# Interleaving the first weight composition with the first layer's prologue body on the tensor engine

A Trainium2 kernel in raw Bass, reviewed for correctness before it was run.

## The reference

~~~python
import numpy as np
import jax
import jax.numpy as jnp
def _softmax(x, axis=-1):
    return jax.nn.softmax(x, axis=axis)
def _gelu(x):
    return jax.nn.gelu(x, approximate=True)
def _silu(x):
    return jax.nn.silu(x)
def _sigmoid(x):
    return jax.nn.sigmoid(x)
def _layernorm(x, axis=-1, eps=1e-05):
    m = jnp.mean(x, axis=axis, keepdims=True)
    v = jnp.var(x, axis=axis, keepdims=True)
    return (x - m) / jnp.sqrt(v + eps)
def _scatter_add(tgt, idx, src, axis=0):
    return tgt.at[idx].add(src)
def _segment_sum(src, seg, n):
    return jax.ops.segment_sum(src, seg, n)
kernel_name = 'mk_prb_d2_jaxref_r8_4e878e'
def setup_inputs(seed: int=0):
    np.random.seed(seed)
    _w = jnp.asarray
    def _L0_attn_setup():
        import jax, jax.numpy as jnp
        import numpy as np
        B, T, D = (2, 256, 128)
        H = 16
        HD = D // H
        DL = 64
        NR = 64
        EPS = 1.1920929e-07
        def _rms_norm(x, w):
            ms = jnp.mean(jnp.square(x), axis=-1, keepdims=True)
            return x * jax.lax.rsqrt(ms + EPS) * w
        key = jax.random.key(seed)
        ks = jax.random.split(key, 10)
        s = 0.02
        return {'x': jax.random.normal(ks[0], (B, T, D), dtype=jnp.float32), 'W_DQ': jax.random.normal(ks[1], (DL, HD), dtype=jnp.float32) * s, 'W_UQ': jax.random.normal(ks[2], (HD, DL), dtype=jnp.float32) * s, 'W_DKV': jax.random.normal(ks[3], (2 * DL, HD), dtype=jnp.float32) * s, 'W_UKV': jax.random.normal(ks[4], (2 * HD, 2 * DL), dtype=jnp.float32) * s, 'W_QR': jax.random.normal(ks[5], (NR, HD), dtype=jnp.float32) * s, 'W_KR': jax.random.normal(ks[6], (NR, HD), dtype=jnp.float32) * s, 'W_O': jax.random.normal(ks[7], (HD, HD), dtype=jnp.float32) * s, 'q_norm_w': jnp.ones((HD,), dtype=jnp.float32), 'k_norm_w': jnp.ones((HD,), dtype=jnp.float32)}
    _L0_attn_in = _L0_attn_setup()
    def _L0_ffn_setup():
        import jax, jax.numpy as jnp
        import numpy as np
        DIM = 128
        def _reference_tuple_inner(x, W_r, W_k, W_v, mu_r, mu_k):
            B, T, C = x.shape
            x_prev = jnp.concatenate([jnp.zeros((B, 1, C), x.dtype), x[:, :-1, :]], axis=1)
            xr = mu_r * x + (1.0 - mu_r) * x_prev
            xk = mu_k * x + (1.0 - mu_k) * x_prev
            r = jax.nn.sigmoid(jnp.einsum('btc,dc->btd', xr, W_r))
            k = jnp.einsum('btc,dc->btd', xk, W_k)
            k_act = jnp.square(jax.nn.relu(k))
            out = r * jnp.einsum('btc,dc->btd', k_act, W_v)
            new_state = x[:, -1, :]
            return (out, new_state)
        key = jax.random.key(seed)
        ks = jax.random.split(key, 6)
        B, T, C = (8, 256, DIM)
        x = jax.random.normal(ks[0], (B, T, C), dtype=jnp.float32)
        s = 1.0 / np.sqrt(C)
        W_r = jax.random.uniform(ks[1], (C, C), jnp.float32, -s, s)
        W_k = jax.random.uniform(ks[2], (C, C), jnp.float32, -s, s)
        W_v = jax.random.uniform(ks[3], (C, C), jnp.float32, -s, s)
        mu_r = jax.random.uniform(ks[4], (C,), jnp.float32)
        mu_k = jax.random.uniform(ks[5], (C,), jnp.float32)
        return {'x': x, 'W_r': W_r, 'W_k': W_k, 'W_v': W_v, 'mu_r': mu_r, 'mu_k': mu_k}
    _L0_ffn_in = _L0_ffn_setup()
    def _L1_attn_setup():
        import jax, jax.numpy as jnp
        import numpy as np
        HEADS = 16
        PHI = (1.0 + np.sqrt(5.0)) / 2.0
        def phi_bias(L):
            pos = jnp.arange(L, dtype=jnp.float32) * PHI % 1.0
            dist = jnp.abs(pos[:, None] - pos[None, :])
            return jnp.log(jnp.exp(-dist) + 1e-08)
        key = jax.random.key(seed)
        k1, k2, k3, k4 = jax.random.split(key, 4)
        B, L, D = (2, 256, 128)
        x = jax.random.normal(k1, (B, L, D), dtype=jnp.float32)
        w_qkv = jax.random.normal(k2, (D, 3 * D), dtype=jnp.float32) * D ** (-0.5)
        w_proj = jax.random.normal(k3, (D, D), dtype=jnp.float32) * D ** (-0.5)
        b_proj = jax.random.normal(k4, (D,), dtype=jnp.float32) * 0.01
        return {'x': x, 'w_qkv': w_qkv, 'w_proj': w_proj, 'b_proj': b_proj}
    _L1_attn_in = _L1_attn_setup()
    def _L1_ffn_setup():
        import jax, jax.numpy as jnp
        import numpy as np
        TOP_K = 32
        TEMPERATURE = 1.0
        PARAM_SCALE = 0.02
        def _compose_weight(logits, A, B):
            vals, idx = jax.lax.top_k(logits, TOP_K)
            w = jax.nn.softmax(vals / TEMPERATURE)
            A_sel = A[idx]
            B_sel = B[idx]
            return jnp.einsum('k,kir,kro->io', w, A_sel, B_sel)
        key = jax.random.key(seed)
        ks = jax.random.split(key, 7)
        B, S, D, F, P, R = (2, 128, 128, 512, 32, 64)
        x = jax.random.normal(ks[0], (B, S, D), dtype=jnp.float32)
        fc1_A = jax.random.normal(ks[1], (P, D, R), dtype=jnp.float32) * PARAM_SCALE
        fc1_B = jax.random.normal(ks[2], (P, R, F), dtype=jnp.float32) * PARAM_SCALE
        fc2_A = jax.random.normal(ks[3], (P, F, R), dtype=jnp.float32) * PARAM_SCALE
        fc2_B = jax.random.normal(ks[4], (P, R, D), dtype=jnp.float32) * PARAM_SCALE
        fc1_logits = jax.random.normal(ks[5], (P,), dtype=jnp.float32)
        fc2_logits = jax.random.normal(ks[6], (P,), dtype=jnp.float32)
        return {'x': x, 'fc1_A': fc1_A, 'fc1_B': fc1_B, 'fc2_A': fc2_A, 'fc2_B': fc2_B, 'fc1_logits': fc1_logits, 'fc2_logits': fc2_logits}
    _L1_ffn_in = _L1_ffn_setup()
    _d = {'L0_attn_x': _L0_attn_in['x'], 'L0_attn_W_DQ': _L0_attn_in['W_DQ'], 'L0_attn_W_UQ': _L0_attn_in['W_UQ'], 'L0_attn_W_DKV': _L0_attn_in['W_DKV'], 'L0_attn_W_UKV': _L0_attn_in['W_UKV'], 'L0_attn_W_QR': _L0_attn_in['W_QR'], 'L0_attn_W_KR': _L0_attn_in['W_KR'], 'L0_attn_W_O': _L0_attn_in['W_O'], 'L0_attn_q_norm_w': _L0_attn_in['q_norm_w'], 'L0_attn_k_norm_w': _L0_attn_in['k_norm_w'], 'L0_ffn_W_r': _L0_ffn_in['W_r'], 'L0_ffn_W_k': _L0_ffn_in['W_k'], 'L0_ffn_W_v': _L0_ffn_in['W_v'], 'L0_ffn_mu_r': _L0_ffn_in['mu_r'], 'L0_ffn_mu_k': _L0_ffn_in['mu_k'], 'L1_attn_w_qkv': _L1_attn_in['w_qkv'], 'L1_attn_w_proj': _L1_attn_in['w_proj'], 'L1_attn_b_proj': _L1_attn_in['b_proj'], 'L1_ffn_fc1_A': _L1_ffn_in['fc1_A'], 'L1_ffn_fc1_B': _L1_ffn_in['fc1_B'], 'L1_ffn_fc2_A': _L1_ffn_in['fc2_A'], 'L1_ffn_fc2_B': _L1_ffn_in['fc2_B'], 'L1_ffn_fc1_logits': _L1_ffn_in['fc1_logits'], 'L1_ffn_fc2_logits': _L1_ffn_in['fc2_logits']}
    _x0 = _d['L0_attn_x']
    _d['L0_attn_x'] = jax.random.normal(jax.random.fold_in(jax.random.key(seed), 1), (16, 512, 128), dtype=_x0.dtype)
    del _x0
    return _d
def reference(L0_attn_x, L0_attn_W_DQ, L0_attn_W_UQ, L0_attn_W_DKV, L0_attn_W_UKV, L0_attn_W_QR, L0_attn_W_KR, L0_attn_W_O, L0_attn_q_norm_w, L0_attn_k_norm_w, L0_ffn_W_r, L0_ffn_W_k, L0_ffn_W_v, L0_ffn_mu_r, L0_ffn_mu_k, L1_attn_w_qkv, L1_attn_w_proj, L1_attn_b_proj, L1_ffn_fc1_A, L1_ffn_fc1_B, L1_ffn_fc2_A, L1_ffn_fc2_B, L1_ffn_fc1_logits, L1_ffn_fc2_logits):
    def _L0_attn_ref(x, W_DQ, W_UQ, W_DKV, W_UKV, W_QR, W_KR, W_O, q_norm_w, k_norm_w):
        import jax, jax.numpy as jnp
        import numpy as np
        B, T, D = (2, 256, 128)
        H = 16
        HD = D // H
        DL = 64
        NR = 64
        EPS = 1.1920929e-07
        def _rms_norm(x, w):
            ms = jnp.mean(jnp.square(x), axis=-1, keepdims=True)
            return x * jax.lax.rsqrt(ms + EPS) * w
        b, t, d = x.shape
        scale = HD ** (-0.5)
        xh = x.reshape(b, t, H, HD).transpose(0, 2, 1, 3)
        c_q = jnp.einsum('bhtd,ld->bhtl', xh, W_DQ)
        q_c = jnp.einsum('bhtl,dl->bhtd', c_q, W_UQ)
        q_c_norm = _rms_norm(q_c, q_norm_w)
        q_r = jnp.einsum('bhtd,rd->bhtr', q_c_norm, W_QR)
        q = jnp.concatenate([q_c_norm, q_r], axis=-1)
        c_kv = jnp.einsum('bhtd,ld->bhtl', xh, W_DKV)
        kv = jnp.einsum('bhtl,dl->bhtd', c_kv, W_UKV)
        k_c, v_c = (kv[..., :HD], kv[..., HD:])
        k_c_norm = _rms_norm(k_c, k_norm_w)
        k_r = jnp.einsum('bhtd,rd->bhtr', xh, W_KR)
        k = jnp.concatenate([k_c_norm, k_r], axis=-1)
        scores = jnp.einsum('bhqd,bhkd->bhqk', q, k) * scale
        causal = jnp.triu(jnp.full((t, t), -jnp.inf, dtype=scores.dtype), k=1)
        attn = jax.nn.softmax(scores + causal, axis=-1)
        ctx = jnp.einsum('bhqk,bhkd->bhqd', attn, v_c)
        out = jnp.einsum('bhtd,od->bhto', ctx, W_O)
        return out.transpose(0, 2, 1, 3).reshape(b, t, d)
    def _L0_ffn_ref(x, W_r, W_k, W_v, mu_r, mu_k):
        import jax, jax.numpy as jnp
        import numpy as np
        DIM = 128
        def _reference_tuple_inner(x, W_r, W_k, W_v, mu_r, mu_k):
            B, T, C = x.shape
            x_prev = jnp.concatenate([jnp.zeros((B, 1, C), x.dtype), x[:, :-1, :]], axis=1)
            xr = mu_r * x + (1.0 - mu_r) * x_prev
            xk = mu_k * x + (1.0 - mu_k) * x_prev
            r = jax.nn.sigmoid(jnp.einsum('btc,dc->btd', xr, W_r))
            k = jnp.einsum('btc,dc->btd', xk, W_k)
            k_act = jnp.square(jax.nn.relu(k))
            out = r * jnp.einsum('btc,dc->btd', k_act, W_v)
            new_state = x[:, -1, :]
            return (out, new_state)
        return _reference_tuple_inner(x, W_r, W_k, W_v, mu_r, mu_k)[0]
    def _L1_attn_ref(x, w_qkv, w_proj, b_proj):
        import jax, jax.numpy as jnp
        import numpy as np
        HEADS = 16
        PHI = (1.0 + np.sqrt(5.0)) / 2.0
        def phi_bias(L):
            pos = jnp.arange(L, dtype=jnp.float32) * PHI % 1.0
            dist = jnp.abs(pos[:, None] - pos[None, :])
            return jnp.log(jnp.exp(-dist) + 1e-08)
        B, L, D = x.shape
        H = HEADS
        Dh = D // H
        scale = Dh ** (-0.5)
        qkv = (x @ w_qkv).reshape(B, L, 3, H, Dh)
        q = jnp.transpose(qkv[:, :, 0], (0, 2, 1, 3))
        k = jnp.transpose(qkv[:, :, 1], (0, 2, 1, 3))
        v = jnp.transpose(qkv[:, :, 2], (0, 2, 1, 3))
        attn = jnp.einsum('bhid,bhjd->bhij', q, k) * scale
        attn = attn + phi_bias(L)[None, None]
        attn = jax.nn.softmax(attn, axis=-1)
        out = jnp.einsum('bhij,bhjd->bhid', attn, v)
        out = jnp.transpose(out, (0, 2, 1, 3)).reshape(B, L, D)
        return out @ w_proj + b_proj
    def _L1_ffn_ref(x, fc1_A, fc1_B, fc2_A, fc2_B, fc1_logits, fc2_logits):
        import jax, jax.numpy as jnp
        import numpy as np
        TOP_K = 32
        TEMPERATURE = 1.0
        PARAM_SCALE = 0.02
        def _compose_weight(logits, A, B):
            vals, idx = jax.lax.top_k(logits, TOP_K)
            w = jax.nn.softmax(vals / TEMPERATURE)
            A_sel = A[idx]
            B_sel = B[idx]
            return jnp.einsum('k,kir,kro->io', w, A_sel, B_sel)
        W1 = _compose_weight(fc1_logits, fc1_A, fc1_B)
        W2 = _compose_weight(fc2_logits, fc2_A, fc2_B)
        h = jax.nn.gelu(jnp.einsum('bsd,df->bsf', x, W1))
        return jnp.einsum('bsf,fd->bsd', h, W2)
    x = L0_attn_x
    xn = _layernorm(x, axis=-1)
    x = x + _L0_attn_ref(xn, L0_attn_W_DQ, L0_attn_W_UQ, L0_attn_W_DKV, L0_attn_W_UKV, L0_attn_W_QR, L0_attn_W_KR, L0_attn_W_O, L0_attn_q_norm_w, L0_attn_k_norm_w) + _L0_ffn_ref(xn, L0_ffn_W_r, L0_ffn_W_k, L0_ffn_W_v, L0_ffn_mu_r, L0_ffn_mu_k)
    xn = _layernorm(x, axis=-1)
    x = x + _L1_attn_ref(xn, L1_attn_w_qkv, L1_attn_w_proj, L1_attn_b_proj) + _L1_ffn_ref(xn, L1_ffn_fc1_A, L1_ffn_fc1_B, L1_ffn_fc2_A, L1_ffn_fc2_B, L1_ffn_fc1_logits, L1_ffn_fc2_logits)
    return x
_drawn_inputs = setup_inputs
def setup_inputs(seed=0):
    import zlib
    import numpy as np
    out = dict(_drawn_inputs(seed))
    spreads = {'L0_attn_q_norm_w': (1.0, 0.6), 'L0_attn_k_norm_w': (1.0, 0.6)}
    factors = {'L0_attn_W_DQ': 8.0,
     'L0_attn_W_UQ': 8.0,
     'L0_attn_W_DKV': 8.0,
     'L0_attn_W_UKV': 8.0,
     'L0_attn_W_QR': 8.0,
     'L0_attn_W_KR': 8.0,
     'L0_attn_W_O': 8.0,
     'L0_ffn_W_r': 3.145,
     'L0_ffn_mu_r': 6.176,
     'L1_attn_b_proj': 37.015,
     'L1_ffn_fc1_A': 8.0,
     'L1_ffn_fc1_B': 8.0,
     'L1_ffn_fc2_A': 8.0,
     'L1_ffn_fc2_B': 8.0,
     'L1_ffn_fc1_logits': 8.0,
     'L1_ffn_fc2_logits': 8.0,
     'L1_attn_w_qkv': 3.125,
     'L1_attn_w_proj': 3.155}
    for name, (base, spread) in spreads.items():
        noise = np.random.default_rng([zlib.crc32(name.encode()), seed]).standard_normal(out[name].shape)
        drawn = base * np.exp(spread * noise) if base else spread * noise
        out[name] = jnp.asarray(drawn.astype(out[name].dtype))
    for name, factor in factors.items():
        out[name] = (out[name] * factor).astype(out[name].dtype)
    return out
~~~

## The kernel before

This version passed the check below.

Parts that the change does not touch are left out, as marked.

~~~python
from contextlib import ExitStack
from itertools import zip_longest
import concourse.bass as bass
from concourse import mybir
F32 = mybir.dt.float32
BF16 = mybir.dt.bfloat16
ALU = mybir.AluOpType
ACT = mybir.ActivationFunctionType
AX_X = mybir.AxisListType.X
P = 128
NB, T, D = 16, 512, 128
H, HD = 16, 8
NT = T // P
G = 4
NG = H // G
FF = 512
NF = FF // P
PRIM, RANK = 32, 64
NC = PRIM * RANK // P
VW = 32
SCALE = float(HD) ** -0.5
LN_EPS = 1e-5
RMS_EPS = 1.1920929e-07
NEG = -1e30
GELU_C, GELU_K = 0.7978845608028654, 0.044715
Q_PARTS = (0, 0, 1, 0, 1, 2)
K_PARTS = (0, 1, 0, 2, 1, 0)
TERMS = len(Q_PARTS)
POOL_HEADS = (1, 2, 1, 2)
MROW = 96
KROWS = MROW + 2
FIRST, LAST = -2, NB
STEADY, PAIRS = 2, 6
PACKS = {
    0: (((0, 0),), ((2, 0), (2, 1)), ((0, 1),), ((1, 0), (3, 0)), ((0, 2),), ((1, 1), (3, 1)), ((0, 3),),
        ((2, 2), (2, 3)), ((1, 2), (3, 2)), ((1, 3), (3, 3))),
    1: tuple(((kt, j),) for kt in range(NT) for j in range(G)),
}
TILES = [[(p, pack, tile) for p, pack in enumerate(PACKS[layer]) for tile in pack] for layer in range(2)]
PACK_ROWS = len(PACKS[0])
EXPS = [len(PACKS[layer]) for layer in range(2)]
def place(layer, kt, j):
    if layer == 1:
        return G * kt + j, 0, T
    width = T - P * kt
    row, column = {0: (j, 0), 1: (G + j, 0), 3: (G + j, T - P), 2: (2 * G + j // 2, 2 * P * (j % 2))}[kt]
    return row, column, width
WORK_USES = {
    0: {"OT0": (2, 0, -1), "MT0": (4, 0, 0), "FR": (6, 0, 1), "FK": (8, 0, 1), "FV": (12, 1, 1),
        "XT": (16, 0, 2), "OT1": (18, 0, -1), "MT1": (20, 0, 0), "PJ0": (22, 0, 2), "PJ1": (25, 0, 2),
        "PJ2": (28, 0, 2), "PJ3": (31, 0, 2), "OT2": (34, 0, 0), "MT2": (36, 0, 0), "FT": (40, 0, 1),
        "QT": (47, 0, 2), "OT3": (50, 0, 0), "MT3": (52, 0, 1), "KT": (55, 0, 2)},
    1: {"OT0": (2, 0, -1), "MT0": (4, 0, 0), "H0": (6, 0, 1), "H1": (10, 0, 1), "H2": (14, 0, 1),
        "OT1": (18, 0, -1), "MT1": (20, 0, 0), "XT": (21, 0, 2), "H3": (22, 0, 1), "AT": (26, 0, -1),
        "PR": (28, 1, -1), "VP": (32, 0, 1), "OT2": (34, 0, 0), "MT2": (36, 0, 0), "QT": (40, 0, 2),
        "KT": (44, 0, 2), "OT3": (49, 0, 0), "MT3": (51, 0, 1), "Y": (53, 5, 1)},
}
OTHER_WORK = {
    0: {"MIX": (1, 1), "LN": (6, 2), "NORM": (12, 2), "SQUARE": (33, 2), "MEAN": (35, 2), "ROOT": (40, 2),
        "SCALE_QK": (43, 2), "VALUES": (17, 1), "POST": (20, -1)},
    1: {"LN": (6, 2), "NORM": (13, 2)},
}
USES = [sorted(((n, use[2]) for n, use in WORK_USES[layer].items()), key=lambda n: WORK_USES[layer][n[0]][0])
        for layer in range(2)]
class Body:
    def __init__(self, layer, number, i=None):
        self.layer, self.number, self.i = layer, number, i
        self.beside = None
    def has(self, off):
        return 0 <= self.number + off < NB
    def parity(self, off):
        return (self.number + off) % 2
    def due(self, name, slot):
        at = {**WORK_USES[self.layer], **OTHER_WORK[self.layer]}[name]
        return at[0] == slot and self.has(at[-1])
    def out(self, name, slot, more=0):
        at, later, off = WORK_USES[self.layer][name]
        return at + later + more == slot and self.has(off)
    def after(self, name, slot, later):
        at, off = OTHER_WORK[self.layer][name]
        return at + later == slot and self.has(off)
    def count(self, per, extra=0, off=0):
        fixed = per * (self.number + off) + extra
        return fixed if self.i is None else self.i * (2 * per) + fixed
    def use(self, name):
        table = USES[self.layer]
        before = sum(1 for n in range(FIRST, self.number) for _, off in table if 0 <= n + off < NB)
        for n, off in table:
            if n == name:
                break
            before += self.has(off)
        return before if self.i is None else self.i * (2 * len(table)) + before
    def other_layers_uses(self, name):
        other = self.beside
        slot = WORK_USES[self.layer][name][0] + (other.layer == 0)
        table = USES[other.layer]
        before = sum(1 for n in range(FIRST, other.number) for _, off in table if 0 <= n + off < NB)
        return before + sum(1 for n, off in table if WORK_USES[other.layer][n][0] < slot and other.has(off))
def run(body):
    for _ in body:
        pass
def run_first_layer(eng, body):
    for n in range(FIRST + 1, STEADY):
        run(body(Body(0, n)))
    with eng.Fori(0, PAIRS) as i:
        for n in (STEADY, STEADY + 1):
            run(body(Body(0, n, i)))
    for n in range(STEADY + 2 * PAIRS, LAST - 1):
        run(body(Body(0, n)))
def run_both_layers(body, n):
    old, new = Body(0, LAST - 1 + n), Body(1, FIRST + n)
    old.beside, new.beside = new, old
    for _ in zip_longest(body(old), body(new)):
        pass
def run_second_layer(eng, body):
    for n in range(FIRST + 2, STEADY):
        run(body(Body(1, n)))
    with eng.Fori(0, PAIRS) as i:
        for n in (STEADY, STEADY + 1):
            run(body(Body(1, n, i)))
    for n in range(STEADY + 2 * PAIRS, LAST + 1):
        run(body(Body(1, n)))
def wait(eng, sem, value):
    if not isinstance(value, int) or value > 0:
        eng.wait_ge(sem, value)
def wait_apart(eng, sem, value, passed):
    if not isinstance(value, int):
        eng.wait_ge(sem, value)
        eng.sem_inc(passed, 1)
    elif value > 0:
        eng.wait_ge(sem, value)
def build(nc, a, out):
    x_in = a["L0_attn_x"]
    x1_dram = nc.dram_tensor("x1_between_layers", (NB, T, D), F32).ap()
    parts_dram = nc.dram_tensor("parts_scratch", (2, 3, P, T), BF16).ap()
    x_src = {0: x_in, 1: x1_dram}
    x_dst = {0: x1_dram, 1: out}
    with ExitStack() as ctx:
        def sb(name, shape, dt=F32):
            return ctx.enter_context(nc.sbuf_tensor(name, shape, dt))
        def sem(name):
            return ctx.enter_context(nc.semaphore(name))
        s1 = ctx.enter_context(nc.psum_tensor("scores_for_max", [P, NT, T], F32))
        st = ctx.enter_context(nc.psum_tensor("scores_transposed", [P, 2, T], F32))
        acc = ctx.enter_context(nc.psum_tensor("pv_acc", [P, T], F32))
        work = ctx.enter_context(nc.psum_tensor("work", [P, T], F32))
        stacks = sb("stacks", [P, 2, 2, H * T], BF16)
        qs = [stacks[:, p, 0, :].rearrange("p (h n) -> p h n", h=H) for p in range(2)]
        ks = [stacks[:, p, 1, :].rearrange("p (h n) -> p h n", h=H) for p in range(2)]
        probs = sb("probs", [P, 2 * PACK_ROWS, T])
        vals = sb("vals", [P, 2, NT, H, VW])
        big = sb("big", [P, NT, 512])
        parts = sb("parts", [P, 2, 3, T], BF16)
        xnT = sb("xnT", [P, 2, T + 1])
        x_tile = sb("x_tile", [P, NT, D])
        xn = sb("xn", [P, NT, D])
        x_res = sb("x_res", [P, NT, D])
        x_new = sb("x_new", [P, NT, D])
        att = sb("att", [P, NT, H * HD])
        attT = sb("attT", [P, T])
        accS = sb("accS", [P, T])
        ffn = sb("ffn", [P, 2, NT, D])
        rest = sb("rest", [P, 2, T])
        fa = sb("fa", [P, T])
        fb = sb("fb", [P, T])
        fc = sb("fc", [P, T])
        fd = sb("fd", [P, T])
        stats = sb("stats", [P, NT, 6])
# ... lines 169 to 193 left out
        small = sb("small", [P, 8, HD])
        ukv_v = sb("ukv_v", [HD, P])
        rep = sb("rep", [P, 7, H, HD])
        lall = sb("lall", [P, 2, PRIM])
        lcol = sb("lcol", [P, 2, NC])
        lst = sb("lst", [P, 2, 4])
        setup_in = sem("setup_in")
        later_in = sem("later_in")
        ones_in = sem("ones_in")
        compose_in = [sem(f"compose_in{i}") for i in range(4)]
        setup_dve = sem("setup_dve")
        setup_act = sem("setup_act")
        setup_pe = sem("setup_pe")
        setup_pool = sem("setup_pool")
        rep_chain = sem("rep_chain")
        passed = sem("passed")
        ready = sem("ready")
        S = []
        for layer in range(2):
            S.append({n: sem(f"{n}_{layer}") for n in (
                "x_loaded", "res_loaded", "parts_stored", "stack_loaded", "mrow_loaded", "x_stored",
                "work_full", "work_taken",
                "st_ready", "s1_ready", "pv_done",
                "exp_done", "acc_taken", "sq_done", "tanh_done", "part0_done", "part1_done", "root_done",
                "vals_done",
                "red_done", "msplit", "ln", "xn_done", "mix_done", "rms", "rest_done",
                "rec", "gelu", "hidden_done", "emul_dve",
                "part2_done", "post",
                "pow_ln", "kact_done", "masked", "emul_pool", "k_done")})
        block = ctx.enter_context(nc.Block())
        ENGINES = 5
        SETUP_LOADS, LATER_LOADS = 19, 9
        def border(eng, n):
            eng.drain().then_inc(ready, 1)
            eng.wait_ge(ready, ENGINES * n)
        stage_b1 = probs[:, 0:NC].rearrange("p a n -> p (a n)")
        stage_a1 = vals[:, 0].rearrange("p a b n -> p (a b n)")
        stage_b2 = vals[:, 1].rearrange("p a b n -> p (a b n)")
        stage_a2 = stacks[:, 0].rearrange("p s n -> p (s n)").bitcast(F32)
        @block.sync
        def _(sp):
            loads = [
                (small[0:64, 0, :], a["L0_attn_W_DQ"]), (small[0:64, 1, :], a["W_UQ_T"]),
                (small[:, 2, :], a["L0_attn_W_DKV"]), (small[:, 3, :], a["W_UKV_K_T"]),
                (small[0:64, 4, :], a["L0_attn_W_KR"]), (small[0:64, 5, :], a["L0_attn_W_QR"]),
                (ukv_v[:], a["L0_attn_W_UKV"][HD:2 * HD, :]), (small[0:HD, 6, :], a["W_O_T"]),
                (ident[:], a["ident"]), (causal[:], a["causal"]), (blocks[:], a["blocks"]),
                (normw[:, 0, :], a["L0_attn_q_norm_w"].unsqueeze(0).broadcast_to([P, HD])),
                (normw[:, 1, :], a["L0_attn_k_norm_w"].unsqueeze(0).broadcast_to([P, HD])),
                (lall[:, 0, :], a["L1_ffn_fc1_logits"].unsqueeze(0).broadcast_to([P, PRIM])),
                (lall[:, 1, :], a["L1_ffn_fc2_logits"].unsqueeze(0).broadcast_to([P, PRIM])),
            ]
            for dst, src in loads:
                sp.dma_start(dst, src).then_inc(setup_in, 16)
            for l, name in enumerate(("L1_ffn_fc1_logits", "L1_ffn_fc2_logits")):
                pairs = a[name].rearrange("(c two) -> two c", two=2)
                for two in range(2):
                    sp.dma_start(lcol[64 * two:64 * two + 64, l, :],
                                 pairs[two:two + 1, :].broadcast_to([64, NC]),
                                 allow_slow_non_contiguous=True).then_inc(setup_in, 16)
            def body(B):
                s, layer = S[B.layer], B.layer
                def load_stack(side):
                    wait_apart(sp, s["parts_stored"], B.count(32, 32, 1), passed)
                    wait_apart(sp, s["st_ready"], B.count(NG * EXPS[layer], 0), passed)
                    dst = (qs, ks)[side][B.parity(1)]
                    for t, part in enumerate((Q_PARTS, K_PARTS)[side]):
                        sp.dma_start(dst[8 * t:8 * t + 8, :, :],
                                     parts_dram[side, part].rearrange("(h d) n -> d h n", d=HD)
                                     ).then_inc(s["stack_loaded"], 16)
                for u in range(NG):
                    if u == 0 and B.has(2):
                        wait_apart(sp, s["xn_done"], B.count(NT, 0, 2), passed)
                        sp.dma_start(x_tile[:], x_src[layer][B.count(1, 2)].rearrange("(t p) f -> p t f", p=P)
                                     ).then_inc(s["x_loaded"], 16)
                    if u == 0 and B.has(-1):
                        wait_apart(sp, s["post"], B.count(2, 0, -1), passed)
                        sp.dma_start(x_res[:], x_src[layer][B.count(1, -1)].rearrange("(t p) f -> p t f", p=P)
                                     ).then_inc(s["res_loaded"], 16)
                    off = (u + 1) // NG
                    nu = (u + 1) % NG
                    if B.has(off):
                        wait_apart(sp, s["work_taken"], B.use(f"MT{u}") + 1, passed)
                        for part in range(2):
                            sp.dma_start(
                                qs[B.parity(off)][MROW + part:MROW + part + 1, G * nu:G * nu + G, :]
                                .rearrange("p j (x n) -> p (j x) n", n=P),
                                mT[16 * part:16 * part + 16, :]).then_inc(s["mrow_loaded"], 16)
                    if u == 0 and B.has(1):
                        load_stack(0)
                        load_stack(1)
                    if u == 1 and B.has(-1):
                        wait_apart(sp, s["post"], B.count(2, 2, -1), passed)
                        sp.dma_start(x_dst[layer][B.count(1, -1)].rearrange("(t p) f -> p t f", p=P),
                                     x_new[:]).then_inc(s["x_stored"], 16)
                    if u == 3 and B.has(2):
                        wait_apart(sp, s["stack_loaded"], B.count(2 * TERMS * 16, 0, 2), passed)
                        for side in range(2):
                            wait_apart(sp, s["part2_done"], B.count(2, side + 1, 2), passed)
                            sp.dma_start(parts_dram[side].rearrange("a f n -> f a n"), parts[:, side]
                                         ).then_inc(s["parts_stored"], 16)
                    yield
            run(body(Body(0, FIRST)))
            sp.wait_ge(setup_pool, 3)
            sp.dma_start(stacks[MROW:KROWS, 0, 1, :], stacks[MROW:KROWS, 1, 1, :]).then_inc(ones_in, 16)
            sp.wait_ge(ones_in, 16)
            border(sp, 1)
            run_first_layer(sp, body)
            old = S[0]
            sp.wait_ge(old["xn_done"], NT * NB)
            sp.wait_ge(old["x_stored"], 16 * (LAST - 2))
            sp.wait_ge(old["stack_loaded"], 2 * TERMS * 16 * NB)
            run_both_layers(body, 0)
            sp.wait_ge(old["st_ready"], NG * EXPS[0] * NB)
            run_both_layers(body, 1)
            sp.wait_ge(old["x_stored"], 16 * NB)
            border(sp, 2)
            run_second_layer(sp, body)
            sp.wait_ge(S[1]["x_stored"], 16 * NB)
            border(sp, 3)
        @block.tensor
        def _(pe):
            mm, tr = nc.tensor.matmul, nc.tensor.transpose
            pe.wait_ge(setup_dve, 2)
            mm(work[:, 0:HD], ukv_v[:], small[0:HD, 6, :], start=True, stop=True).then_inc(setup_pe, 1)
            mm(s1[:, 0, 0:P], rep[0:64, 0].rearrange("p h d -> p (h d)"), rep[0:64, 1].rearrange("p h d -> p (h d)"),
               start=True, stop=True)
            mm(s1[:, 0, P:2 * P], rep[:, 2].rearrange("p h d -> p (h d)"), rep[:, 3].rearrange("p h d -> p (h d)"),
               start=True, stop=True)
            mm(s1[:, 0, 2 * P:3 * P], rep[0:64, 4].rearrange("p h d -> p (h d)"),
               rep[0:64, 5].rearrange("p h d -> p (h d)"), start=True, stop=True)
            pe.wait_ge(setup_dve, 3)
            mm(s1[:, 0, 3 * P:4 * P], rep[:, 2].rearrange("p h d -> p (h d)"), rep[:, 6].rearrange("p h d -> p (h d)"),
               start=True, stop=True).then_inc(setup_pe, 1)
            def compose():
                pe.wait_ge(setup_dve, 6)
                pe.wait_ge(compose_in[1], 16)
                for c in range(NC):
                    last = mm(st[:, 0, :], stage_a1[:, P * c:P * c + P], stage_b1[:, FF * c:FF * c + FF],
                              start=(c == 0), stop=(c == NC - 1))
                last.then_inc(setup_pe, 1)
                run(body(Body(0, FIRST)))
                pe.wait_ge(setup_dve, 7)
                pe.wait_ge(compose_in[2], 16)
                for f in range(NF):
                    for c in range(NC):
                        last = mm(st[:, 1, P * f:P * f + P], stage_a2[:, FF * c + P * f:FF * c + P * f + P],
                                  stage_b2[:, P * c:P * c + P], start=(c == 0), stop=(c == NC - 1))
                last.then_inc(setup_pe, 1)
            def body(B):
                s, layer = S[B.layer], B.layer
                def claim(name):
                    wait(pe, s["work_taken"], B.use(name))
                    if B.beside:
                        wait(pe, S[B.beside.layer]["work_taken"], B.other_layers_uses(name))
                def taken_out(name):
                    pe.wait_ge(s["work_taken"], B.use(name) + 1)
                def pv(off, pu, kt):
                    if layer == 0:
                        pe.wait_ge(s["masked"], B.count(NG * NT, pu * NT + kt + 1, off))
                    else:
                        pe.wait_ge(s["emul_pool"], B.count(NG * NT, pu * NT + kt + 1, off))
                        if kt == NT - 1:
                            pe.wait_ge(s["emul_dve"], B.count(NG, pu + 1, off))
                    if kt == 0:
                        wait(pe, s["acc_taken"], B.count(NG, pu, off))
                        if pu == 0 and layer == 0:
                            pe.wait_ge(s["vals_done"], B.count(1, 1, off))
                    q0 = P * kt if layer == 0 else 0
                    for j in range(G):
                        row, column, width = place(layer, kt, j)
                        row += PACK_ROWS * (pu % 2) if layer == 0 else 0
                        last = mm(acc[32 * j:32 * j + 32, q0:T], vals[:, B.parity(off), kt, G * pu + j, :],
                                  probs[:, row, column:column + width], start=(kt == 0), stop=(kt == NT - 1),
                                  skip_group_check=True)
                    last.then_inc(s["pv_done"], 1)
                def scores_t(u, i):
                    number, pack, (kt, j) = TILES[layer][i]
                    if i == 0:
                        pe.wait_ge(s["mrow_loaded"], B.count(NG * 32, 32 * u + 32))
                    if (kt, j) == pack[0]:
                        wait(pe, s["exp_done"], B.count(NG * EXPS[layer], EXPS[layer] * u + number - 1))
                    q0 = P * kt if layer == 0 else 0
                    column = place(layer, kt, j)[1]
                    h, p = G * u + j, B.parity(0)
                    last = mm(st[:, number % 2, column:column + T - q0], ks[p][0:KROWS, h, P * kt:P * kt + P],
                              qs[p][0:KROWS, h, q0:T], start=True, stop=True)
                    if (kt, j) == pack[-1]:
                        last.then_inc(s["st_ready"], 1)
                def scores_max(off, su, jh, qt):
                    if su == 0 and jh == 0 and qt == 0:
                        pe.wait_ge(s["stack_loaded"], B.count(2 * TERMS * 16, 2 * TERMS * 16, off))
                    wait(pe, s["red_done"], B.count(64, 16 * su + 4 * jh + qt - 3, off))
                    h, p = G * su + jh, B.parity(off)
                    k1 = P * (qt + 1) if layer == 0 else T
                    last = mm(s1[:, qt, 0:k1], qs[p][0:MROW, h, P * qt:P * qt + P], ks[p][0:MROW, h, 0:k1],
                              start=True, stop=(layer == 1))
                    if layer == 0:
                        last = mm(s1[:, qt, P * qt:k1], identb[:], causalb[:], start=False, stop=True)
                    last.then_inc(s["s1_ready"], 1)
                def other(slot):
                    u, full = slot // 16, s["work_full"]
                    oo, ou = (-1, u + 2) if u < 2 else (0, u - 2)
                    mo, mu_ = (u + 1) // NG, (u + 1) % NG
                    if B.due(f"OT{u}", slot):
                        claim(f"OT{u}")
                        pe.wait_ge(s["acc_taken"], B.count(NG, ou + 1, oo))
                        for qt in range(NT):
                            last = tr(work[:, P * qt:P * qt + P], accS[:, P * qt:P * qt + P], ident[:])
                        last.then_inc(full, 1)
                    if B.due(f"MT{u}", slot):
                        claim(f"MT{u}")
                        pe.wait_ge(s["msplit"], B.count(2 * NG, 2 * mu_ + 2, mo))
                        tr(work[0:2 * G * NT, 0:P // 2].bitcast(BF16), msp[:].rearrange("p a b -> p (a b)"),
                           identb[:]).then_inc(full, 1)
                    if B.due("XT", slot):
                        claim("XT")
                        pe.wait_ge(s["xn_done"], B.count(NT, NT, 2))
                        for t in range(NT):
                            last = tr(work[:, P * t:P * t + P], xn[:, t, :], ident[:])
                        last.then_inc(full, 1)
                    if layer == 0:
                        for n, name in enumerate(("FR", "FK")):
                            if B.due(name, slot):
                                claim(name)
                                pe.wait_ge(s["mix_done"], B.count(4, 2 * n + 2, 1))
                                mm(work[:], wrkv[:, n, :], (fa, fb)[n][:], start=True, stop=True).then_inc(full, 1)
                        if B.due("FV", slot):
                            claim("FV")
                            pe.wait_ge(s["kact_done"], B.count(1, 1, 1))
                            mm(work[:], wrkv[:, 2, :], fd[:], start=True, stop=True).then_inc(full, 1)
                        for t in range(NT):
                            if B.due(f"PJ{t}", slot):
                                claim(f"PJ{t}")
                                if t == 0:
                                    taken_out("XT")
                                mm(work[:], xnT[:, B.parity(2), 1 + P * t:1 + P * t + P],
                                   wcat[:].rearrange("p a n -> p (a n)"), start=True, stop=True).then_inc(full, 1)
                        if B.due("FT", slot):
                            claim("FT")
                            taken_out("FV")
                            for t in range(NT):
                                last = tr(work[:, P * t:P * t + P], fa[:, P * t:P * t + P], ident[:])
                            last.then_inc(full, 1)
                        for side, name in enumerate(("QT", "KT")):
                            if B.due(name, slot):
                                claim(name)
                                if side == 0:
                                    pe.wait_ge(s["rms"], B.count(4, 4, 2))
                                else:
                                    pe.wait_ge(s["k_done"], B.count(2, 2, 2))
                                for t in range(NT):
                                    last = tr(work[:, P * t:P * t + P], big[:, t, P * side:P * side + P], ident[:])
                                last.then_inc(full, 1)
                    else:
                        for f in range(NF):
                            if B.due(f"H{f}", slot):
                                claim(f"H{f}")
                                mm(work[:], w1[:, P * f:P * f + P], xnT[:, B.parity(1), 1:T + 1],
                                   start=True, stop=True).then_inc(full, 1)
                        if B.due("AT", slot):
                            claim("AT")
                            taken_out("OT1")
                            for t in range(NT):
                                last = tr(work[:, P * t:P * t + P], att[:, t, :], ident[:])
                            last.then_inc(full, 1)
                        if B.due("PR", slot):
                            claim("PR")
                            taken_out("AT")
                            for t in range(NT):
                                last = mm(work[:, P * t:P * t + P], attT[:, P * t:P * t + P], wproj[:],
                                          start=True, stop=True)
                            last.then_inc(full, 1)
                        if B.due("VP", slot):
                            claim("VP")
                            for t in range(NT):
                                last = mm(work[:, P * t:P * t + P],
# ... lines 471 to 473 left out
                        for t in range(NT):
                            if B.out("Y", slot, t - WORK_USES[1]["Y"][1]):
# ... lines 476 to 481 left out
                                if t == NT - 1:
                                    last.then_inc(full, 1)
                        for side, name in enumerate(("QT", "KT")):
                            if B.due(name, slot):
                                claim(name)
# ... lines 487 to 513 left out
        def _(act):
# ... lines 515 to 523 left out
            def load_for_compose(n):
                stage, name = compose_loads[n]
                act.dma_start(stage.rearrange("p (c n) -> p c n", c=NC),
                              a[name].rearrange("(c p) n -> p c n", p=P)).then_inc(compose_in[n], 16)
            act.wait_ge(setup_in, 16 * SETUP_LOADS)
            load_for_compose(0)
# ... lines 530 to 533 left out
            load_for_compose(3)
            act.wait_ge(setup_dve, 4)
            for l in range(2):
                fn(lall[:, l, :], lall[:, l, :], ACT.Exp, bias=lst[:, l, 1:2], accum_out=lst[:, l, 2:3])
                fn(lcol[:, l, :], lcol[:, l, :], ACT.Exp, bias=lst[:, l, 1:2]).then_inc(setup_act, 1)
            def body(B):
# ... lines 540 to 543 left out
                def other(slot):
# ... lines 545 to 550 left out
                    if B.out("XT", slot):
                        filled("XT")
                        fn(xnT[:, B.parity(2), 1:T + 1], work[:], ACT.Copy).then_inc(taken, 1)
                    for side, name in enumerate(("QT", "KT")):
                        if B.out(name, slot):
                            first_part(side)
# ... lines 557 to 619 left out
                for u in range(NG):
                    for kt in range(NT):
                        for j in range(G):
# ... lines 623 to 639 left out
                            yield
            run(body(Body(0, FIRST)))
            border(act, 1)
            run_first_layer(act, body)
# ... lines 644 to 651 left out
        def _(dve):
            v = nc.vector
            dve.wait_ge(setup_in, 16 * SETUP_LOADS)
            v.tensor_copy(causalb[:], causal[:])
            v.tensor_copy(identb[:], ident[:]).then_inc(setup_dve, 1)
            for n in range(6):
                rows = P if n in (2, 3) else 64
                last = v.tensor_copy(rep[0:rows, n], small[0:rows, n, :].unsqueeze(1).broadcast_to([rows, H, HD]))
            last.then_inc(setup_dve, 1)
            dve.wait_ge(setup_pe, 1)
            v.tensor_copy(rep[:, 6], work[:, 0:HD].unsqueeze(1).broadcast_to([P, H, HD])).then_inc(setup_dve, 1)
            for l in range(2):
                last = v.reduce_max(lst[:, l, 0:1], lall[:, l, :], AX_X)
            last.then_inc(rep_chain, 1)
            dve.wait_ge(rep_chain, 1)
            for l in range(2):
                last = v.tensor_scalar(lst[:, l, 1:2], lst[:, l, 0:1], -1.0, None, ALU.mult)
            last.then_inc(setup_dve, 1)
            dve.wait_ge(setup_act, 2)
            for l in range(2):
# ... lines 672 to 684 left out
            v.tensor_tensor(other_map, other_map, normw[:, 0, :].unsqueeze(1).broadcast_to([P, H, HD]), ALU.mult)
            v.memset(xnT[:, :, 0:1], 0.0).then_inc(setup_dve, 1)
            def weigh(l):
                dve.wait_ge(compose_in[3 * l], 16)
                rows = (stage_a1, stage_b2)[l].rearrange("p (c n) -> p c n", c=NC)
                v.tensor_tensor(rows, rows, lcol[:, l, :].unsqueeze(2).broadcast_to([P, NC, P]),
                                ALU.mult).then_inc(setup_dve, 1)
            def rest_of_setup():
                weigh(1)
# ... lines 694 to 703 left out
            def body(B):
# ... lines 705 to 722 left out
                def other(slot):
# ... lines 724 to 745 left out
                    if B.due("NORM", slot):
                        dve.wait_ge(s["pow_ln"], B.count(1, 1, 2))
                        for t in range(NT):
                            v.tensor_scalar(xn[:, t, :], x_tile[:, t, :], mv[:, t, 0:1], rstd[:, t:t + 1],
                                            ALU.subtract, ALU.mult).then_inc(s["xn_done"], 1)
                    for side, name in enumerate(("QT", "KT")):
                        if B.out(name, slot, 1):
                            leave_rest(side)
                        if layer == 1 and B.out(name, slot, 3):
                            third_part(side)
                    if layer == 0:
                        if B.due("MIX", slot):
                            xt = xnT[:, B.parity(1), :]
                            for n, mix in enumerate((fa, fb)):
                                link(v.tensor_scalar(mix[:], xt[:, 1:T + 1], mu[:, n:n + 1], None, ALU.mult),
                                     "mix_done", 4, 2 * n + 1, 1)
# ... lines 762 to 838 left out
            weigh(0)
            run(body(Body(0, FIRST)))
            rest_of_setup()
            border(dve, 1)
            run_first_layer(dve, body)
            dve.wait_ge(S[0]["part2_done"], 2 * NB)
            run_both_layers(body, 0)
            dve.wait_ge(S[0]["work_taken"], Body(0, LAST).use("OT0"))
            run_both_layers(body, 1)
            border(dve, 2)
# ... lines 849 to 851 left out
        def _(pool):
# ... lines 853 to 865 left out
            def body(B):
# ... lines 867 to 871 left out
                def other(slot):
# ... lines 873 to 875 left out
                    if layer == 0:
# ... lines 877 to 887 left out
                        if B.after("SCALE_QK", slot, 1):
# ... lines 889 to 894 left out
                            g.tensor_tensor(k, k, big[:, :, 2 * P:3 * P], ALU.add).then_inc(s["k_done"], 1)
                        for side, name in enumerate(("QT", "KT")):
                            if B.out(name, slot, 3):
                                third_part(side)
                def mask(off, u, kt):
                    exps = max(n for n, pack in enumerate(PACKS[0]) if (kt, G - 1) in pack) + 1
                    wait_apart(pool, s["exp_done"], B.count(NG * EXPS[0], EXPS[0] * u + exps, off), passed)
                    row, column, width = place(0, kt, 0)
# ... lines 903 to 909 left out
                for u in range(NG):
                    for kt in range(NT):
# ... lines 912 to 923 left out
                        for j in range(G):
                            other(16 * u + 4 * kt + j)
                            yield
            run(body(Body(0, FIRST)))
            rest_of_setup()
            border(pool, 1)
# ... lines 930 to 935 left out
def kernel(**inputs):
# ... lines 937 to 951 left out
    send["mu_k"] = f["L0_ffn_mu_k"].reshape(P, 1)
    send["fc1_A_T"] = f["L1_ffn_fc1_A"].transpose(0, 2, 1).reshape(NC * P, D)
    send["fc1_B"] = f["L1_ffn_fc1_B"].reshape(NC * P, FF)
    send["fc2_A_T"] = f["L1_ffn_fc2_A"].transpose(0, 2, 1).reshape(NC * P, FF)
    send["fc2_B"] = f["L1_ffn_fc2_B"].reshape(NC * P, D)
    n = _np.arange(P)
    send["ident"] = _np.eye(P, dtype=_np.float32)
# ... lines 959 to 964 left out
    for name, value in send.items():
        value = _np.ascontiguousarray(value)
        arrays[f"in_{name}_dram"] = value
        args[name] = nc.dram_tensor(f"in_{name}_dram", value.shape, _mybir.dt.from_np(value.dtype),
                                    kind="ExternalInput").ap()
    out = nc.dram_tensor("out_0_dram", (NB, T, D), _mybir.dt.float32, kind="ExternalOutput").ap()
# ... lines 971 to 974 left out
~~~

## The change

The tensor engine used to wait for the large fc1 factor loads and finish all sixteen matmuls of W1 before it started the prologue body of the first layer. The new code starts that body as soon as the projection maps are ready. It drops one composition matmul into every second slot from slot 24 on. The accumulation in `st[:, 0, :]` is thus spread through the body's idle slots, and the 4 MiB load hides behind the first transposes and projections.

~~~diff
--- before.py
+++ after.py
@@ -29,8 +29,9 @@
 POOL_HEADS = (1, 2, 1, 2)
 MROW = 96
 KROWS = MROW + 2
 FIRST, LAST = -2, NB
+COMPOSE_FROM = 24
 STEADY, PAIRS = 2, 6
 PACKS = {
     0: (((0, 0),), ((2, 0), (2, 1)), ((0, 1),), ((1, 0), (3, 0)), ((0, 2),), ((1, 1), (3, 1)), ((0, 3),),
         ((2, 2), (2, 3)), ((1, 2), (3, 2)), ((1, 3), (3, 3))),
@@ -325,15 +326,20 @@
             pe.wait_ge(setup_dve, 3)
             mm(s1[:, 0, 3 * P:4 * P], rep[:, 2].rearrange("p h d -> p (h d)"), rep[:, 6].rearrange("p h d -> p (h d)"),
                start=True, stop=True).then_inc(setup_pe, 1)
             def compose():
-                pe.wait_ge(setup_dve, 6)
-                pe.wait_ge(compose_in[1], 16)
-                for c in range(NC):
+                pe.wait_ge(setup_dve, 5)
+                c = 0
+                for slot, _ in enumerate(body(Body(0, FIRST))):
+                    if slot < COMPOSE_FROM or slot % 2 or c == NC:
+                        continue
+                    if c == 0:
+                        pe.wait_ge(setup_dve, 6)
+                        pe.wait_ge(compose_in[1], 16)
                     last = mm(st[:, 0, :], stage_a1[:, P * c:P * c + P], stage_b1[:, FF * c:FF * c + FF],
                               start=(c == 0), stop=(c == NC - 1))
+                    c += 1
                 last.then_inc(setup_pe, 1)
-                run(body(Body(0, FIRST)))
                 pe.wait_ge(setup_dve, 7)
                 pe.wait_ge(compose_in[2], 16)
                 for f in range(NF):
                     for c in range(NC):
~~~

## The check

The check is the build for the chip, then a run in the instruction-level simulator with its race detector on. The run must end, and the outputs must be finite and agree with the reference within bounds. The ways it can end:

A. it passes
B. a data race: two accesses to the same memory (SBUF, PSUM or DRAM) that nothing orders, a PSUM bank conflict among them
C. a semaphore race: a wait that different increments can meet, or an increment or clear that is not ordered with a wait and can change what the wait sees
D. deadlock or hang: instructions wait on each other for ever, whether the build finds the cycle, the simulator stops, or the run times out
E. NaN or inf turns up in an output or on the way
F. wrong values: finite, but they differ from the reference by more than the check allows
G. a read of memory that was never written or still holds another tile's data, or an access out of bounds
H. the build refuses the kernel: no space, an operand or instruction that the hardware rules do not allow, or a check of the builder such as low-precision accumulation
I. the chip stops the program with an error

## The review, before the run

**Trip count.** `NC = 32 * 64 // 128 = 16`. The eligible slots are 24, 26, ..., 54, which is exactly sixteen. The first layer's `TILES` holds 16 tiles per `u`, and the slot tables run to 58, so the tensor body should yield 64 times; its loop is not shown. The `continue` never leaves the generator early, so the body is emitted whole. `start` is set at c = 0 and `stop` at c = 15, and `last` is bound.

**What the prologue body does.** `Body(0, FIRST)` has number -2, so `has(off)` holds only for off = 2. On the tensor engine that leaves XT (16), PJ0 to PJ3 (22, 25, 28, 31), QT (47) and KT (55). All write `work`. `scores_t` (off 0), `scores_max` (off 0 or 1) and `pv` do not run.

**PSUM.** `s1` takes four banks, `st` two, `acc` one and `work` one. The open group lives in the bank of `st[:, 0]`, and the interleaved transposes and projections start and stop in `work`. A first matmul clears bits only in its own bank (the Trainium skill, "PSUM — Partial Sum Buffer"), so the partial sum survives. Nothing else touches `st` before `setup_pe` reaches 3.

**`setup_dve` counts.** The visible increments are 1 (`identb`), 2 (`rep`), 3 (`rep[:, 6]`) and 4 (`lst`). The `xnT` memset gives 5, `weigh(0)` 6 and `weigh(1)` 7. The old waits at 6 and 7 passed, which confirms this numbering. The new `pe.wait_ge(setup_dve, 5)` covers the last `other_map` write, hence `wcat`, as well as `ident`. The DVE's read of the setup product in `work` was already covered by 3.

**Staging buffers.** `stage_a1` is weighted before 6, and `stage_b1` is guarded by `compose_in[1]`. Both waits stand before c = 0. These bytes are `vals[:, 0]` and `probs[:, 0:16]`, which now stay live through the prologue. VALUES has offset 1, so it first writes `vals` in body -1, after `border(..., 1)`. Exponentials have offset 0 and come later still. Work at offset 2 goes to `xnT`, `big`, `rest`, `parts` and scratch. The scratch cannot be `probs` or `vals`, since both are in use in the steady state.

**Deadlock.** `setup_pe` now reaches 3 at slot 54 instead of before the body, so an engine that waited for 3 ahead of its own prologue would hang. The DVE runs `weigh(0)`, then the body, then `rest_of_setup()`. The pool runs its body, then `rest_of_setup()`. ACT goes from its body straight to the border. At slot 24 the tensor engine waits for `weigh(0)`, which precedes the DVE body and so was done when XT got `xn_done`. It also waits for a load that the old order already needed before the body. No cycle is visible.

**Increment on `last`.** It is attached to the slot-54 matmul after KT was emitted. The tensor engine completes matmuls in order, so all sixteen are covered. Only the tensor engine visibly raises `setup_pe`, and the order 3, 4 is unchanged.

**Later reuse.** Clearing of `vals[:, 0]` or the copy of the ones row belongs to the deferred setup. Even an order taken only from KT's transposes would hold, because slot 54 precedes slot 55. The second composition still waits for 7 and `compose_in[2]`.

**Numerics.** Operands and summation order are the same.

**Least trusted place.** The unseen pool setup before its prologue body. A wait there for `setup_pe` 3 would hang, and a clear of `vals` or `probs` that leaned on the old order through XT or PJ would race. The names and call order speak against both.

Chances: A 87%, B 4%, C 1%, D 4%, E 0.5%, F 1%, G 0.5%, H 1.5%, I 0.5%.

Forecast: A

## The result

The version passed the check.

## Which parts matter

Each of these was run through the same check:

- the change without its part at lines 329 to 335 (from `pe.wait_ge(setup_dve, 6)`) of the kernel before: passed the check

## Why

The change moves tensor-engine work in program order and alters no operand. The sixteen W1 matmuls now sit between the slots of the prologue body.

**The count.** `NC` is 32 · 64 / 128 = 16. From `COMPOSE_FROM = 24`, the even slots 24 to 54 are sixteen. Layer 0's packs hold 16 tiles per `u`, so the body should have 64 slots, though its loop is left out. `continue` skips the matmul but still advances the body. A start above 32 would be the slip here. From 34, only fifteen even slots remain up to 62, so the term c = 15 and its `stop` would be lost.

**The open accumulation.** The group stays open in `st[:, 0, :]`, a full 2 KiB bank. In `Body(0, FIRST)` the number is -2, so only offset 2 is live: XT, PJ0 to PJ3, QT and KT. All of them write `work`, which is another bank. On trn2 a first matmul clears written-bits only in its own bank (the Trainium skill, "PSUM — Partial Sum Buffer"). W1's partial sum fills the whole bank of `st[:, 0]`, so had PJ1 to PJ3 or QT shared that bank, they would have written over the partial sum themselves.

**The inputs.** `if c == 0:` stands in front of both `pe.wait_ge(setup_dve, 6)` and `pe.wait_ge(compose_in[1], 16)`. The first covers the weighted `stage_a1`, the second the load into `stage_b1`. Engine order carries them to the other fifteen matmuls. Without the second wait, nothing visible would order slot 24 after that load.

**The body's start.** `pe.wait_ge(setup_dve, 5)` covers the `xnT` memset and the DVE writes before it. The first tensor instruction of the body, XT, also waits for `xn_done`. The DVE raises that in its body, after `weigh(0)`. By the visible code, XT therefore still follows the weighting. What has been taken off its path is the wait for `compose_in[1]` and the sixteen matmuls. The wait at 5 looks redundant for the same reason (not run without it).

**The longer life of the staging bytes.** `stage_a1` is `vals[:, 0]` and `stage_b1` is `probs[:, 0:NC]`. VALUES has offset 1 and the exponentials have offset 0, so neither runs in body -2. The next bodies come after `border(...)`, which every engine must reach.

**The signal.** `last.then_inc(setup_pe, 1)` still fires once, on the sixteenth matmul. Matmuls complete in order, so the third `setup_pe` increment still means that W1 is whole. An increment inside the loop would have raised the third before W1 was whole.

**No cycle.** In code order, the tensor engine passes XT, then waits at slot 24, then signals W1. The DVE runs `weigh(0)`, then its body, then `rest_of_setup()`. The pool likewise runs its body before `rest_of_setup()`. An engine that needed `setup_pe` at 3 before its own prologue work could have hung, because XT, PJ0 to PJ3 and QT stand before the sixteenth matmul and depend on prologue work of other engines. The pass shows that none does.

**What the runs settle.** The version as changed passed. The run without lines 329 to 335 restores the old order, and it passed too. Both orders therefore pass this check, but that run does not isolate any single wait, the slot spacing or the starting slot. The readers of `st` and the rest of the setup are left out above, so their exact waits are known only through the pass. No timing is shown, so the gain is open.

## On a chip

The pass does not measure how much of the fc1 load is hidden on a chip; no timing is shown. That an open group survives starting matmuls in another bank rests on the skill's PSUM page, which reports it as measured on trn2. No chip run of this kernel is shown.

## The review in hindsight

The forecast was right. Three steps decided it: counting "24, 26, ..., 54, which is exactly sixteen", reducing `Body(0, FIRST)` to its offset-2 work, which writes only `work`, and placing each engine's `rest_of_setup()` after its prologue body.

The review put its least trust in the unseen pool setup and argued from names and call order that it would not wait for `setup_pe` 3 or clear the staging bytes early. The pass bears that out.

One point was seen but not followed through. The review noted that `weigh(0)` "precedes the DVE body and so was done when XT got `xn_done`". It follows that the new wait at 5 does little by itself, and that the prologue does not really start as soon as the projection maps are ready. This bears on the gain, not on correctness.

The review took 64 slots from the tile list without stating the margin. The last matmul is at slot 54 and even slots run to 62, so four more were free.

## What to carry to other kernels

When an accumulation is spread over another body's slots, count the eligible slots against the number of terms, so that the last term and its `stop` are really issued. Check that no other starting matmul, and no transpose of 1- or 2-byte elements, lands in the bank and quadrants of the open group, since on trn2 it would clear the group's written-bits. Then follow what the delay moves: staging bytes stay live longer and the completion signal comes later, so look for an engine that reuses the bytes or waits for the signal before doing work the body needs.
